# A change to a kernel

A Trainium2 kernel in raw Bass for eight cores. Each change is traced through the code before it is run; then its result is given, and at the end why.

## The inputs

From the reference program:

~~~python
kernel_name = 'mk_seq_postln_d1_jaxref_1024_c6b7c8'
~~~

The reference program's inputs, by name, type and shape, before any split over the cores:

~~~text
L0_attn_x: float32 [8, 2048, 1024]
L0_attn_Wq: float32 [1024, 1024]
L0_attn_bq: float32 [1024]
L0_attn_Wk: float32 [1024, 1024]
L0_attn_bk: float32 [1024]
L0_attn_Wv: float32 [1024, 1024]
L0_attn_bv: float32 [1024]
L0_attn_Wo: float32 [1024, 1024]
L0_attn_bo: float32 [1024]
L0_attn_Wrf: float32 [1, 16, 64, 64]
L0_ffn_base_W: float32 [1024, 1024]
L0_ffn_base_b: float32 [1024]
L0_ffn_disc_mu: float32 [8, 1024]
L0_ffn_disc_sigma: float32 [8, 1024]
L0_ffn_down_W: float32 [8, 1024, 64]
L0_ffn_down_b: float32 [8, 64]
L0_ffn_up_W: float32 [8, 64, 1024]
L0_ffn_up_b: float32 [8, 1024]
L0_ffn_conv_W: float32 [8, 1024, 1024]
L0_ffn_conv_b: float32 [8, 1024]
~~~

## The kernel

This version passes the check below. Parts that the changes do not touch are left out, as marked.

~~~python
from contextlib import ExitStack
import numpy as np
import concourse.bass as bass
import concourse.mybir as mybir
from concourse.bass_utils import run_bass_kernel_spmd
F32 = mybir.dt.float32
BF16 = mybir.dt.bfloat16
AF = mybir.ActivationFunctionType
ALU = mybir.AluOpType
AX = mybir.AxisListType
NCORES = 8
L = 2048
D = 1024
C = 8
LT = 16
# ... lines 16 to 24 left out
Y_MSTAT = 3072
Y_MCOLS = 3312
# ... lines 27 to 46 stand in the diff
        return nc.dram_tensor(name, shape, dt, kind="ExternalInput").ap()
    xT = din("xT", [128, C * L])
    xtok = din("xtok", [L, D])
    xtok_t = xtok.rearrange("(t p) d -> p t d", p=128)
    wq = din("wq", [128, C * D])
# ... lines 52 to 54 left out
    wbase = din("wbase", [128, C * D])
# ... lines 56 to 61 left out
    convb = din("convb", [E, D])
    identb = din("identb", [128, 128])
    negmask = din("negmask", [128, 128])
    onesf = din("onesf", [128, 128], F32)
# ... lines 66 to 72 stand in the diff
        def sb(name, shape, dt=BF16):
            return ctx.enter_context(nc.sbuf_tensor(name, shape, dt))
        def pst(name):
            return ctx.enter_context(nc.psum_tensor(name, [128, 512], F32))
        xt = sb("xt", [128, 16384])
        xr = sb("xr", [128, 16384])
        ekr = sb("ekr", [128, 16384])
        w1 = sb("w1", [128, 8192])
        w2 = sb("w2", [128, 8192])
        w3 = sb("w3", [128, 8192])
        w4 = sb("w4", [128, 8192])
        yt = sb("yt", [128, 8192])
        gt = sb("gt", [128, 8192])
        kring = sb("kring", [128, 3072])
        nring = sb("nring", [128, 1024])
        w0pb = sb("w0pb", [128, C * 128])
        smallsb = sb("smallsb", [128, 152], F32)
        identb_s = sb("identb_s", [128, 128])
        negmask_s = sb("negmask_s", [128, 128])
        onesf_s = sb("onesf_s", [128, 128], F32)
        blk1_s = sb("blk1_s", [128, 128], F32)
        pidx_s = sb("pidx_s", [128, 1], F32)
        eidx_s = sb("eidx_s", [128, 8], F32)
# ... lines 96 to 103 stand in the diff
        expidx = sb("expidx", [128, 1], mybir.dt.uint32)
        bdcol = sb("bdcol", [64, 1], F32)
        lnst = sb("lnst", [128, 80], F32)
        epscol = sb("epscol", [128, 1], F32)
# ... lines 108 to 110 left out
        mstat = yt.bitcast(F32)[:, Y_MSTAT:Y_MSTAT + 240]
        mcols = yt.bitcast(F32)[:, Y_MCOLS:Y_MCOLS + 16]
        lterm = yt.bitcast(F32)[:, Y_LTERM:Y_LTERM + 128]
# ... lines 114 to 122 stand in the diff
            return ctx.enter_context(nc.semaphore(name))
        d_const = sem("d_const")
# ... lines 125 to 129 left out
        d_xr = [sem(f"d_xr{i}") for i in range(4)]
        d_wv = sem("d_wv")
# ... lines 132 to 138 stand in the diff
        d_wct = [sem(f"d_wct{i}") for i in range(4)]
        d_wu = sem("d_wu")
# ... lines 141 to 145 left out
        dcol_mm = sem("dcol_mm")
        z_mm = sem("z_mm")
# ... lines 148 to 157 stand in the diff
        loss_mm = sem("loss_mm")
        m_mm = sem("m_mm")
        base_mm = sem("base_mm")
        h_mm = sem("h_mm")
        out_mm = sem("out_mm")
        k_ev = sem("k_ev")
# ... lines 164 to 170 stand in the diff
        lna = sem("lna")
        rsa = sem("rsa")
# ... lines 173 to 184 left out
        drow_ev = sem("drow_ev")
        dblk_ev = sem("dblk_ev")
# ... lines 187 to 201 stand in the diff
        e_ch = sem("e_ch")
# ... lines 203 to 206 left out
        st_ad = sem("st_ad")
# ... lines 208 to 211 left out
        phn = sem("phn")
# ... lines 213 to 217 left out
        def lnd(i):
# ... lines 219 to 240 stand in the diff
            return e[:, :, c * 128:c * 128 + 128]
# ... lines 242 to 245 left out
        def _(t):
            for i in range(33):
                if i < 32:
                    ltb, c = divmod(i, 8)
# ... lines 250 to 253 left out
                    elif c == 0:
                        t.wait_ge(d_xt[ltb - 1], 16)
                    for kc in range(C):
                        if i == 0 and kc % 2 == 0:
                            t.wait_ge(d_x0[kc // 2], 16)
                        mm = t.matmul(pb[i % 2][:, 0:512],
# ... lines 260 to 262 left out
                    mm.then_inc(k_mm, 1)
# ... lines 264 to 278 left out
            for g in range(16):
# ... lines 280 to 282 left out
                for lt in range(LT):
                    if g == 0 and lt % 4 == 0:
                        t.wait_ge(d_xr[lt // 4], 16)
                    mm = t.matmul(pb[g % 4][:, 0:512],
# ... lines 287 to 289 left out
                mm.then_inc(y_mm, 1)
                if g == 1:
                    t.wait_ge(acc_a, 24)
                    t.wait_ge(d_const, 80)
                    for c in range(C):
                        mm = t.matmul(pb[4][:, c:c + 1], acc[:, c * 128:c * 128 + 128],
                                      onesf_s[:, 0:1], start=True, stop=True)
                    mm.then_inc(dcol_mm, 1)
# ... lines 298 to 301 left out
                if g == 5:
                    t.wait_ge(d_ch, 5)
                    t.wait_ge(d_ident, 16)
                    for c in range(C):
                        t.matmul(pb[6 + c // 4][0:1, (c % 4) * 128:(c % 4) * 128 + 128],
# ... lines 307 to 312 stand in the diff
            t.wait_ge(drow_ev, 1)
            t.wait_ge(y_ev, 16)
            for s in range(C + 1):
                if s < C:
                    if s >= 2:
                        t.wait_ge(nt_ev, s - 1)
                    for kc in range(C):
                        b = kc * 1024 + s * 128
                        t.matmul(pb[s % 2][:, 0:128], w3[:, b:b + 128], yt[:, b:b + 128],
                                 start=(kc == 0), stop=False)
                    t.matmul(pb[s % 2][:, 0:128], kring[0:1, s * 128:s * 128 + 128],
                             kring[0:1, 2048 + s * 128:2176 + s * 128],
                             start=False, stop=True).then_inc(n_mm, 1)
# ... lines 326 to 331 stand in the diff
                        o = pb[2 + 2 * (c % 2) + half][:, 0:512]
                        mm = t.matmul(o, nring[:, c * 128:c * 128 + 128],
                                      w4[:, c * 1024 + half * 512:c * 1024 + half * 512 + 512],
                                      start=True, stop=(c > 0))
                        if c == 0:
                            mm = t.matmul(o, dprow[:],
                                          kring[0:1, 1024 + half * 512:1536 + half * 512],
                                          start=False, stop=True)
                        mm.then_inc(g_mm, 1)
# ... lines 341 to 347 stand in the diff
                t.wait_ge(x2t_ev, lt + 1)
                base(lt, oh, bank, True).then_inc(base_mm, 1)
# ... lines 350 to 391 stand in the diff
                if g in BSTEP:
# ... lines 393 to 460 stand in the diff
            for ltb in range(4):
                if ltb >= 2:
                    t.wait_ge(h_ev, ltb - 1)
                for kc in range(C):
                    mm = t.matmul(pb[6 + ltb % 2][0:64, 0:512],
                                  w3[:, W3_WD + kc * 64:W3_WD + kc * 64 + 64],
# ... lines 467 to 475 stand in the diff
                if kc % 2 == 0:
                    t.wait_ge(d_wct[kc // 2], 16)
                for oh in range(2):
                    mm = t.matmul(pb[6 + oh][0:65, 0:512],
# ... lines 480 to 482 left out
            mm.then_inc(m_mm, 1)
            for i, lt in enumerate(LAST):
                if i >= 4:
                    t.wait_ge(o_ap, i - 3)
                for oh in range(2):
                    bank = pb[2 * (i % 4) + oh]
# ... lines 489 to 503 left out
        def _(a):
            a.preload_act_table_set("natural_log_exp_and_others")
            a.wait_ge(d_const, 80)
            for i in range(33):
                if i < 32:
# ... lines 509 to 511 left out
                    a.activation(kt(i), pb[i % 2][:, 0:512], AF.Identity,
                                 bias=smallsb[:, 8 + i % 8:9 + i % 8], scale=1.0).then_inc(k_ev, 1)
                if i >= 1:
                    n = i - 1
                    a.wait_ge(ek_mm, n + 1)
                    a.activation(ek4(n), pb[2 + n % 2][:].rearrange("p (j f) -> p j f", j=4),
                                 AF.Exp, bias=0.0, scale=1.0).then_inc(ek_ex, 1)
            for g in range(16):
                half, kc = divmod(g, 8)
                a.wait_ge(y_mm, g + 1)
                a.activation(yt[:, kc * 1024 + half * 512:kc * 1024 + half * 512 + 512],
                             pb[g % 4][:, 0:512], AF.Identity, bias=0.0,
                             scale=1.0).then_inc(y_ev, 1)
            for c in range(C):
                a.wait_ge(g_mm, 2 * c + 1)
                a.activation(gt[:, c * 1024:c * 1024 + 512], pb[2 + 2 * (c % 2)][:, 0:512],
# ... lines 528 to 533 stand in the diff
                    a.wait_ge(nma, lt + 1)
                    a.activation(xr[:, lt * 1024:lt * 1024 + 512], zst[lt % 3][:, 0:512],
                                 AF.Identity, bias=ls[:, 16:17], scale=ls[:, 15:16])
# ... lines 537 to 558 stand in the diff
                    a.wait_ge(aga, lt + 1)
                    a.activation(ls[:, 14:15], ls[:, 13:14], AF.Ln, bias=epscol[:],
                                 scale=1.0).then_inc(lna, 1)
# ... lines 562 to 574 stand in the diff
                a.activation(w3[0:64, W3_H + ltb * 512:W3_H + ltb * 512 + 512],
                             pb[6 + ltb % 2][0:64, 0:512], AF.Relu, bias=bdcol[:],
                             scale=1.0).then_inc(h_ev, 1)
            a.wait_ge(m_mm, 1)
            a.activation(w3[0:64, W3_MSEL:W3_MSEL + 512], pb[6][0:64, 0:512], AF.Identity,
                         bias=0.0, scale=1.0)
            a.activation(w3[0:64, W3_MSEL + 512:W3_MSEL + 1024], pb[7][0:64, 0:512],
                         AF.Identity, bias=0.0, scale=1.0).then_inc(m_ev, 1)
            for s in range(LT + 1):
                if s >= 1:
# ... lines 585 to 589 left out
                    for oh in range(2):
                        x = a.activation(zst[i % 3][:, oh * 512:oh * 512 + 512],
                                         pb[2 * (i % 4) + oh][:, 0:512], AF.Identity,
                                         bias=ls[:, 16:17], scale=ls[:, 15:16])
                    x.then_inc(o_ap, 1)
                if s < LT:
                    ls = lns(s)
                    a.wait_ge(agb, s + 1)
                    a.activation(ls[:, 14:15], ls[:, 13:14], AF.Ln, bias=epscol[:],
                                 scale=1.0).then_inc(lnb, 1)
                    a.wait_ge(lnb, s + 1)
                    a.activation(ls[:, 15:16], ls[:, 14:15], AF.Exp, bias=0.0,
                                 scale=-0.5).then_inc(rsb, 1)
        @blk.vector
# ... lines 604 to 609 stand in the diff
                    if i >= 3:
                        v.wait_ge(ek_mm, i - 2)
                    v.tensor_mul(k2(i), kt(i), kt(i)).then_inc(k2_sq, 1)
                if i >= 1:
# ... lines 614 to 617 left out
                    if n < 8:
                        v.tensor_reduce(a_c, ek4(n).rearrange("p j f -> p f j"), AX.X,
                                        ALU.add).then_inc(acc_r, 1)
                    else:
                        v.tensor_reduce(acct[n % 2], ek4(n).rearrange("p j f -> p f j"), AX.X,
                                        ALU.add).then_inc(acc_r, 1)
# ... lines 624 to 628 left out
            v.tensor_copy(dcol[:, 0:8], pb[4][:, 0:8]).then_inc(d_ch, 1)
            v.wait_ge(z_mm, 1)
            v.reciprocal(dcol[:, 8:16], pb[5][:, 0:8]).then_inc(d_ch, 1)
            v.wait_ge(d_ch, 2)
            v.tensor_mul(dcol[:, 16:24], dcol[:, 0:8], dcol[:, 8:16]).then_inc(d_ch, 1)
            v.wait_ge(d_ch, 3)
            v.tensor_scalar(dcol[:, 16:24], dcol[:, 16:24], EPS_ATTN, None,
                            ALU.add).then_inc(d_ch, 1)
            v.wait_ge(d_ch, 4)
            v.tensor_copy(dbf[:, 0:8], dcol[:, 0:8])
            v.tensor_copy(dbf[:, 8:16], dcol[:, 16:24]).then_inc(d_ch, 1)
            v.wait_ge(drow_mm, 1)
            v.tensor_copy(kring[0:1, 2048:2560], pb[6][0:1, 0:512])
# ... lines 642 to 651 stand in the diff
                    if c == 0:
                        v.wait_ge(v_nz, 1)
                    v.wait_ge(n_mm, c + 1)
                    v.tensor_scalar(nring[0:64, c * 128:c * 128 + 64], pb[c % 2][0:64, 0:64],
                                    dcol[0:64, 8 + c:9 + c], None, ALU.mult)
                    v.tensor_scalar(nring[64:128, c * 128 + 64:c * 128 + 128],
                                    pb[c % 2][64:128, 64:128], dcol[64:128, 8 + c:9 + c], None,
                                    ALU.mult).then_inc(nt_ev, 1)
                if s >= 1:
                    c = s - 1
# ... lines 662 to 693 stand in the diff
                if 0 <= lt < LT and odd == 0:
                    ls = lns(lt)
                    v.wait_ge(rsa, lt + 1)
                    v.scalar_tensor_tensor(ls[:, 16:17], ls[:, 12:13], -1.0, ls[:, 15:16],
                                           ALU.mult, ALU.mult).then_inc(nma, 1)
                n = g - S_ADD
                if 0 <= n < 32:
                    lt, half = divmod(n, 2)
                    z = zst[lt % 3][:, half * 512:half * 512 + 512]
                    ls = lns(lt)
                    v.wait_ge(wo_mm, n + 1)
                    if lt >= 3:
                        v.wait_ge(x2_ap, lt - 2)
                    v.tensor_add(z, pb[5 + half][:, 0:512],
                                 xr[:, lt * 1024 + half * 512:lt * 1024 + half * 512 + 512]
                                 ).then_inc(res_ad, 1)
                    v.wait_ge(res_ad, n + 1)
                    v.bn_stats(ls[:, half * 6:half * 6 + 6], z).then_inc(bna, 1)
# ... lines 712 to 757 stand in the diff
            x.then_inc(m_ch, 1)
            m3 = mcols.rearrange("p (c k) -> p c k", c=C)
            v.wait_ge(m_ch, 1)
            v.tensor_mul(mtmp[:, 0:8], m3[:, :, 0], m3[:, :, 0]).then_inc(m_ch, 1)
            v.wait_ge(m_ch, 2)
            v.tensor_add(m3[:, :, 1], m3[:, :, 1], mtmp[:, 0:8]).then_inc(m_ch, 1)
# ... lines 764 to 766 left out
            v.tensor_mul(lt4[:, 1], iv3[:, :, 1, :],
                         m3[:, :, 0:1].to_broadcast([128, C, 8])).then_inc(l_ch, 2)
            v.wait_ge(l_ch, 2)
            v.tensor_reduce(lsum[:, 0:8], lterm.rearrange("p (k e) -> p e k", e=8), AX.X,
# ... lines 771 to 778 stand in the diff
            v.tensor_scalar(pick[:, 8:16], pb[6][:, 0:8], pick[:, 0:1], None,
                            ALU.is_equal).then_inc(e_ch, 1)
            v.wait_ge(e_ch, 2)
            v.scalar_tensor_tensor(pick[:, 16:24], pick[:, 8:16], -8.0, eidx_s[:], ALU.mult,
                                   ALU.add).then_inc(e_ch, 1)
            v.wait_ge(e_ch, 3)
            v.tensor_reduce(pick[:, 24:25], pick[:, 16:24], AX.X, ALU.min).then_inc(e_ch, 1)
# ... lines 786 to 791 left out
            v.tensor_mul(pick[0:64, 8:16], smallsb[0:64, 144:152],
# ... lines 793 to 799 stand in the diff
            v.tensor_add(bb, bb, w3[64:65, W3_CB:W3_CB + 1024]).then_inc(v_cb, 1)
# ... lines 801 to 807 left out
            for s in range(LT + 1):
                if s < LT:
# ... lines 810 to 813 left out
                    if lt < NST:
                        v.tensor_add(b0[:, 0:512], b0[:, 0:512], zf[lt][:, 0:512])
                        v.tensor_add(b1[:, 0:512], b1[:, 0:512],
                                     zf[lt][:, 512:1024]).then_inc(z_ad, 1)
                        z_done += 1
                if s >= 1:
# ... lines 820 to 822 left out
                    v.scalar_tensor_tensor(ls[:, 16:17], ls[:, 12:13], -1.0, ls[:, 15:16],
                                           ALU.mult, ALU.mult).then_inc(nmb, 1)
# ... lines 825 to 835 left out
        def _(sp):
            for dst, ext in ((smallsb, smalls), (onesf_s, onesf), (blk1_s, blk1),
                             (pidx_s, pidx), (eidx_s, eidx)):
                sp.dma_start(dst[:], ext).then_inc(d_const, 16)
# ... lines 840 to 848 left out
        def _(g):
            g.dma_start(w1[:, 0:1024], wk[:, 0:1024]).then_inc(d_wk[0], 16)
# ... lines 851 to 858 left out
            for i in range(1, 4):
                g.dma_start(xt[:, i * 4096:(i + 1) * 4096], xT[:, i * 4096:(i + 1) * 4096]
                            ).then_inc(d_xt[i - 1], 16)
            g.dma_start(identb_s[:], identb).then_inc(d_ident, 16)
# ... lines 863 to 876 stand in the diff
                g.wait_ge(rden, n + 1)
                g.tensor_mul(phi(n), phi(n), rd(n)).then_inc(phn, 1)
            by_row = bass.IndirectOffsetOnAxis(ap=rowidx[:, 0:1], axis=0)
            g.wait_ge(wo_mm, 32)
# ... lines 881 to 892 left out
def _chunkT(wT):
    m = wT.shape[1]
    return np.ascontiguousarray(
        wT.reshape(8, 128, m).transpose(1, 0, 2).reshape(128, 8 * m))
def prep_inputs(inp):
    f32 = np.float32
    Wq = np.asarray(inp["L0_attn_Wq"], f32)
# ... lines 900 to 902 left out
    Wrf = np.asarray(inp["L0_attn_Wrf"], f32)
# ... lines 904 to 910 stand in the diff
    shared["wo"] = _chunkT(Wo.T)
    shared["wbase"] = _chunkT(baseW.T)
# ... lines 913 to 956 left out
    shared["pidx"] = np.arange(128, dtype=f32).reshape(128, 1)
    shared["eidx"] = np.tile(np.arange(8, 16, dtype=f32), (128, 1))
    b1 = np.zeros((128, 128), f32)
# ... lines 960 to 971 stand in the diff
        m["xT"] = np.ascontiguousarray(
            x[b].T.reshape(8, 128, 4, 512).transpose(1, 2, 0, 3).reshape(128, 16384))
        m["xtok"] = np.ascontiguousarray(x[b])
# ... lines 975 to 981 left out
~~~

## The check

Each version is built for the chip and then run in the instruction-level simulator with its race detector on. The run must end, and the outputs must be finite and agree with the reference within bounds. A version can fail by a data race, a semaphore race, a deadlock, NaN or inf, wrong values, a read of memory that it has not written, or a refusal by the build. The simulator fills memory that was never written with NaN and refuses most reads of bytes that still belong to an earlier tile.

## Change 1, to the kernel above

~~~diff
--- before.py
+++ after.py
@@ -27,20 +27,21 @@
 Y_LTERM = 3328
 Y_DISC = 3456
 Y_MTMP = 3648
-S_TOK = 1
-S_FT = 10
-S_DEN = 11
-S_WO = 20
-S_ADD = 21
-S_RS = 22
-S_AP = 23
-S_X2T = 24
+S_EX = 1
+S_T = 2
+S_DEN = 3
+S_LN = 4
+S_WO = 7
+S_ADD = 8
+S_RS = 9
+S_AP = 10
+S_X2T = 11
 NSTEP = S_X2T + 31
-NST = 7
-HELD = (7, 8, 9)
-LAST = [7, 8, 9, 0, 10, 1, 11, 2, 12, 3, 13, 4, 14, 5, 15, 6]
+NST = 6
+HELD = (6, 7, 8)
+LAST = [6, 7, 8, 0, 9, 1, 10, 2, 11, 3, 12, 13, 4, 14, 15, 5]
 PART = (3, 7, 11, 14, 15)
-BSTEP = [33, 37, 42, 44, 45, 47, 49, 50, 52, 53]
+BSTEP = [33, 34, 35, 36, 37, 38, 39, 40]
 def build_program():
     nc = bass.Bass("TRN2", target_bir_lowering=False)
     def din(name, shape, dt=F32):
@@ -66,7 +67,6 @@
     pidx = din("pidx", [128, 1], F32)
     eidx = din("eidx", [128, 8], F32)
     blk1 = din("blk1", [128, 128], F32)
-    indhl = din("indhl", [32, C * 128])
     out = nc.dram_tensor("out", [L, D], F32, kind="ExternalOutput").ap()
     out_t = out.rearrange("(t p) d -> t p d", p=128)
     with ExitStack() as ctx:
@@ -96,8 +96,7 @@
         dcol = sb("dcol", [128, 24], F32)
         dbf = sb("dbf", [128, 16])
         dprow = sb("dprow", [1, 128])
-        mx = sb("mx", [128, 128], F32)
-        mxhl = sb("mxhl", [128, 256])
+        mx = sb("mx", [128, 24], F32)
         lsum = sb("lsum", [128, 16], F32)
         pick = sb("pick", [128, 32], F32)
         rowidx = sb("rowidx", [128, 1], mybir.dt.uint32)
@@ -114,9 +113,13 @@
         discw = yt.bitcast(F32)[:, Y_DISC:Y_DISC + 192]
         mtmp = yt.bitcast(F32)[:, Y_MTMP:Y_MTMP + 64]
         bb = w3.bitcast(F32)[64:65, W3_BB:W3_BB + 1024]
-        zf = [w2.bitcast(F32)[:, i * 1024:(i + 1) * 1024] for i in range(4)]
-        zf += [w4.bitcast(F32)[:, i * 1024:(i + 1) * 1024] for i in range(NST - 4)]
-        wc = ekr[:, 8192:16384]
+        zf = [w4.bitcast(F32)[:, i * 1024:(i + 1) * 1024] for i in range(4)]
+        zf += [ekr.bitcast(F32)[:, 4096 + i * 1024:5120 + i * 1024] for i in range(NST - 4)]
+        wc = ekr[:, 0:8192]
+        brow = ekr[0:64, 8192:9216]
+        btmp = ekr[32:33, 9216:10240]
+        ones33 = ekr[0:64, 10240:10368]
+        bq33 = gt[:, 4096:4624].rearrange("p (k c m) -> p k c m", k=2, c=C)
         pb = [pst(f"pb{i}") for i in range(8)]
         pbb = [p.bitcast(BF16) for p in pb]
         def sem(name):
@@ -132,7 +135,6 @@
         d_wq = sem("d_wq")
         d_wo = sem("d_wo")
         d_rows = sem("d_rows")
-        d_ind = sem("d_ind")
         d_wbase = sem("d_wbase")
         d_bb = sem("d_bb")
         d_wd = sem("d_wd")
@@ -148,10 +150,10 @@
         drow_mm = sem("drow_mm")
         n_mm = sem("n_mm")
         g_mm = sem("g_mm")
-        q_mm = sem("q_mm")
+        a_mm = sem("a_mm")
+        b_mm = sem("b_mm")
         s_mm = sem("s_mm")
-        mxt_mm = sem("mxt_mm")
-        st_mm = sem("st_mm")
+        t_mm = sem("t_mm")
         den_mm = sem("den_mm")
         wo_mm = sem("wo_mm")
         x2t_mm = sem("x2t_mm")
@@ -164,7 +166,8 @@
         ek_ex = sem("ek_ex")
         y_ev = sem("y_ev")
         g_eva = sem("g_eva")
-        q_ev = sem("q_ev")
+        t_ev = sem("t_ev")
+        x2t_ev = sem("x2t_ev")
         eq_ex = sem("eq_ex")
         den_ln = sem("den_ln")
         rden = sem("rden")
@@ -187,15 +190,17 @@
         nt_ev = sem("nt_ev")
         g_evv = sem("g_evv")
         v_disc = sem("v_disc")
+        b_col = sem("b_col")
+        a_ev = sem("a_ev")
+        b_z = sem("b_z")
+        b_hi = sem("b_hi")
+        b_ev = sem("b_ev")
         mx_rd = sem("mx_rd")
-        mx_hi = sem("mx_hi")
-        mx_lo = sem("mx_lo")
-        shf_ev = sem("shf_ev")
+        sub_ad = sem("sub_ad")
         res_ad = sem("res_ad")
         bna = sem("bna")
         aga = sem("aga")
         nma = sem("nma")
-        x2t_ev = sem("x2t_ev")
         mst_bn = sem("mst_bn")
         m_ch = sem("m_ch")
         l_ch = sem("l_ch")
@@ -219,22 +224,19 @@
             return kring.bitcast(F32)[:, (i % 2) * 512:(i % 2) * 512 + 512]
         def rd(i):
             return kring[:, 2048 + (i % 2) * 512:2560 + (i % 2) * 512]
-        def shf(ltb):
-            return nring[0:32, (ltb % 2) * 512:(ltb % 2) * 512 + 512]
-        def qt(i):
-            return ekr[:, (i % 12) * 512:(i % 12) * 512 + 512]
         def phi(i):
-            return ekr[:, 6144 + (i % 18) * 512:6656 + (i % 18) * 512]
+            return ekr[:, (i % 8) * 512:(i % 8) * 512 + 512]
+        def eqr(i):
+            return ekr[:, 4096 + (i % 3) * 512:4608 + (i % 3) * 512]
+        def subr(i):
+            return ekr.bitcast(F32)[:, 2816 + (i % 2) * 512:3328 + (i % 2) * 512]
         def dblk(c):
-            return ekr[:, 15360 + c * 128:15488 + c * 128]
+            return nring[:, c * 128:c * 128 + 128]
         def w0(c):
             return w0pb[:, c * 128:c * 128 + 128]
         def x2t(lt, kc):
             b = (lt // 4) * 4096 + kc * 512 + (lt % 4) * 128
             return xt[:, b:b + 128]
-        def mxpart(ltb, part):
-            m = mxhl[:, (ltb % 2) * 128:(ltb % 2) * 128 + 128]
-            return m.rearrange("p (j x) -> p j x", j=4)[:, :, part * 16:part * 16 + 16]
         def ek4(i):
             ltb, c = divmod(i, 8)
             e = ekr[:, ltb * 4096:ltb * 4096 + 4096].rearrange("p (j f) -> p j f", j=4)
@@ -307,6 +309,26 @@
                                  dbf[:, c:c + 1], identb_s[:], start=True, stop=True)
                     t.matmul(pb[4][0:1, 128:256], dbf[:, 8:9], identb_s[:], start=True,
                              stop=True).then_inc(drow_mm, 1)
+                if g >= 8:
+                    for i in (2 * g - 16, 2 * g - 15):
+                        qk, qh = divmod(i, 2)
+                        if i == 0:
+                            t.wait_ge(d_wq, 16)
+                            t.wait_ge(drow_ev, 1)
+                        if i >= 2:
+                            t.wait_ge(a_ev, i - 1)
+                        for j in range(4):
+                            wb = (qh * 4 + j) * 1024 + qk * 128
+                            mm = t.matmul(pb[6 + i % 2][:, j * 128:j * 128 + 128],
+                                          w2[:, wb:wb + 128], w0(qh * 4 + j), start=True,
+                                          stop=True)
+                        mm.then_inc(a_mm, 1)
+            t.wait_ge(b_col, 4)
+            for c in range(C):
+                o = pb[4 + c // 4][0:33, (c % 4) * 128:(c % 4) * 128 + 128]
+                t.matmul(o, bq33[:, 0, c, :], w0(c), start=True, stop=False)
+                mm = t.matmul(o, bq33[:, 1, c, :], w0(c), start=False, stop=True)
+            mm.then_inc(b_mm, 1)
             t.wait_ge(d_wv, 16)
             t.wait_ge(d_wo, 16)
             t.wait_ge(d_rows, 16)
@@ -326,6 +348,8 @@
                 if s >= 1:
                     c = s - 1
                     t.wait_ge(nt_ev, c + 1)
+                    if c == 1:
+                        t.wait_ge(b_ev, 1)
                     for half in range(2):
                         if c >= 2:
                             t.wait_ge((g_eva, g_evv)[half], c - 1)
@@ -341,7 +365,7 @@
             def base(lt, oh, bank, alone):
                 for kc in range(C):
                     wb = kc * 1024 + oh * 512
-                    mm = t.matmul(bank[:, 0:512], x2t(lt, kc), w1[:, wb:wb + 512],
+                    mm = t.matmul(bank[:, 0:512], x2t(lt, kc), w2[:, wb:wb + 512],
                                   start=(kc == 0), stop=(alone and kc == C - 1))
                 return mm
             def base_aside(lt, oh, bank):
@@ -350,42 +374,41 @@
             for g in range(NSTEP):
                 n = g
                 if n < 32:
-                    ltb, c = divmod(n, 8)
+                    lt, half = divmod(n, 2)
                     if n == 0:
-                        t.wait_ge(d_wq, 16)
+                        t.wait_ge(a_ev, 16)
                         t.wait_ge(nt_ev, 8)
                     if n >= 2:
-                        t.wait_ge(q_ev, n - 1)
+                        t.wait_ge(sub_ad, n - 1)
                     for kc in range(C):
-                        wb = kc * 1024 + c * 128
-                        xb = ltb * 4096 + kc * 512
-                        mm = t.matmul(pb[n % 2][:, 0:512], w2[:, wb:wb + 128],
-                                      xt[:, xb:xb + 512], start=(kc == 0), stop=(kc == C - 1))
-                    mm.then_inc(q_mm, 1)
-                n = g - S_TOK
+                        wb = kc * 1024 + half * 512
+                        t.matmul(pb[n % 2][:, 0:512], x2t(lt, kc), w1[:, wb:wb + 512],
+                                 start=(kc == 0), stop=False)
+                    t.matmul(pb[n % 2][:, 0:512], ones33[0:33, :],
+                             brow[0:33, half * 512:half * 512 + 512], start=False,
+                             stop=True).then_inc(s_mm, 1)
+                n = g - S_T
                 if 0 <= n < 32:
-                    t.wait_ge(q_ev, n + 1)
+                    t.wait_ge(eq_ex, n + 1)
                     if n == 0:
                         t.wait_ge(g_eva, 8)
                         t.wait_ge(g_evv, 8)
-                    if n >= 1:
-                        t.wait_ge(mx_rd, n)
+                    if n >= 2:
+                        t.wait_ge(t_ev, n - 1)
                     for j in range(4):
-                        mm = t.matmul(pb[2][:, j * 128:j * 128 + 128],
-                                      qt(n)[:, j * 128:j * 128 + 128], w0(n % 8), start=True,
-                                      stop=True)
-                    mm.then_inc(s_mm, 1)
+                        b = j * 128
+                        mm = t.transpose(pbb[2 + n % 2][:, b:b + 128], eqr(n)[:, j * 128:j * 128 + 128],
+                                         identb_s[:])
+                    mm.then_inc(t_mm, 1)
                 n = g - S_WO
                 if 0 <= n < 32:
                     lt, half = divmod(n, 2)
-                    if n % 8 == 0:
-                        t.wait_ge(phn, n + 8)
+                    t.wait_ge(phn, 2 * lt + 2)
                     if n >= 2:
                         t.wait_ge(res_ad, n - 1)
                     for c in range(C):
                         mm = t.matmul(pb[5 + half][:, 0:512],
-                                      phi((lt // 4) * 8 + c)[:, (lt % 4) * 128:
-                                                             (lt % 4) * 128 + 128],
+                                      phi(2 * lt + c // 4)[:, (c % 4) * 128:(c % 4) * 128 + 128],
                                       gt[:, c * 1024 + half * 512:c * 1024 + half * 512 + 512],
                                       start=(c == 0), stop=(c == C - 1))
                     mm.then_inc(wo_mm, 1)
@@ -393,68 +416,50 @@
                     i = BSTEP.index(g)
                     if i == 0:
                         t.wait_ge(d_wbase, 16)
-                        t.wait_ge(q_ev, 32)
+                        t.wait_ge(sub_ad, 32)
                     if i >= 2:
                         t.wait_ge(st_ad, i - 1)
                     base_aside(i // 2, i % 2, pb[i % 2])
-                if g % 8 == 1 and 9 <= g <= 33:
-                    ltb = (g - 9) // 8
-                    t.wait_ge(mx_lo, ltb + 1)
-                    if g > S_X2T:
-                        t.wait_ge(x2t_ev, (g - S_X2T - 1) // 2 + 1)
-                    for j in range(4):
-                        b = (ltb % 2) * 128 + j * 32
-                        mm = t.transpose(pbb[7][0:32, j * 128:j * 128 + 128], mxhl[:, b:b + 32],
-                                         identb_s[:])
-                    mm.then_inc(mxt_mm, 1)
                 n = g - S_DEN
                 if 0 <= n < 32:
                     if n == 0:
                         t.wait_ge(dblk_ev, 1)
-                    t.wait_ge(eq_ex, n + 1)
+                    t.wait_ge(t_ev, n + 1)
                     if n >= 1:
                         t.wait_ge(den_ln, n)
-                    t.matmul(pb[4][:, 0:512], dblk(n % 8), phi(n), start=True,
-                             stop=True).then_inc(den_mm, 1)
-                n = g - S_FT
-                if 0 <= n < 32:
-                    ltb, c = divmod(n, 8)
-                    if n == 0:
-                        t.wait_ge(d_ind, 16)
-                    if c == 0:
-                        t.wait_ge(shf_ev, ltb + 1)
-                    if n >= 1:
-                        t.wait_ge(eq_ex, n)
-                    t.matmul(pb[3][:, 0:512], w0(c), qt(n), start=True, stop=False)
-                    t.matmul(pb[3][:, 0:512], w3[0:32, c * 128:c * 128 + 128], shf(ltb),
-                             start=False, stop=True).then_inc(st_mm, 1)
+                    for j in range(4):
+                        mm = t.matmul(pb[4][:, j * 128:j * 128 + 128], dblk((n % 2) * 4 + j),
+                                      phi(n)[:, j * 128:j * 128 + 128], start=True, stop=True)
+                    mm.then_inc(den_mm, 1)
                 if g == NSTEP - 1:
-                    t.wait_ge(mx_rd, 32)
-                    base_aside(5, 0, pb[2])
+                    t.wait_ge(t_ev, 32)
+                    base_aside(4, 0, pb[2])
                 if g >= S_X2T and (g - S_X2T) % 2 == 0:
                     lt = (g - S_X2T) // 2
                     t.wait_ge(x2_ap, lt + 1)
                     if lt >= 1:
                         t.wait_ge(x2t_ev, lt)
-                    t.wait_ge(shf_ev, min(4, (g - 1) // 8))
                     for c in range(C):
                         mm = t.transpose(pbb[7][:, c * 128:c * 128 + 128],
                                          xr[:, lt * 1024 + c * 128:lt * 1024 + c * 128 + 128],
                                          identb_s[:])
                     mm.then_inc(x2t_mm, 1)
-            t.wait_ge(eq_ex, 32)
-            base_aside(5, 1, pb[3])
+            def held(i, oh):
+                base(HELD[i], oh, pb[2 * i + oh], False)
+            base_aside(4, 1, pb[3])
             t.wait_ge(den_ln, 32)
-            base_aside(6, 0, pb[4])
+            base_aside(5, 0, pb[4])
             t.wait_ge(res_ad, 32)
+            base_aside(5, 1, pb[5])
+            t.wait_ge(st_ad, 8)
+            held(0, 0)
             t.wait_ge(l_ch, 4)
             t.matmul(pb[6][:, 0:8], onesf_s[:], lsum[:, 0:8], start=True,
                      stop=True).then_inc(loss_mm, 1)
-            base_aside(6, 1, pb[5])
-            for i, n_st in ((0, 10), (1, 12)):
-                t.wait_ge(st_ad, n_st)
-                for oh in range(2):
-                    base(HELD[i], oh, pb[2 * i + oh], False)
+            held(0, 1)
+            t.wait_ge(st_ad, 10)
+            held(1, 0)
+            held(1, 1)
             t.wait_ge(d_wd, 16)
             t.wait_ge(e_ch, 2)
             t.wait_ge(x2t_ev, 16)
@@ -467,9 +472,9 @@
                                   xt[:, ltb * 4096 + kc * 512:ltb * 4096 + kc * 512 + 512],
                                   start=(kc == 0), stop=(kc == C - 1))
                 mm.then_inc(h_mm, 1)
-            t.wait_ge(st_ad, 14)
-            for oh in range(2):
-                base(HELD[2], oh, pb[4 + oh], False)
+            t.wait_ge(st_ad, 12)
+            held(2, 0)
+            held(2, 1)
             t.wait_ge(d_wu, 16)
             t.wait_ge(h_ev, 4)
             for kc in range(C):
@@ -528,6 +533,21 @@
                              AF.Identity, bias=0.0, scale=1.0).then_inc(g_eva, 1)
             a.wait_ge(v_eps, 1)
             for g in range(NSTEP):
+                n = g - S_LN
+                if 0 <= n < 32:
+                    a.wait_ge(den_mm, n + 1)
+                    a.activation(lnd(n), pb[4][:, 0:512], AF.Ln, bias=0.0,
+                                 scale=1.0).then_inc(den_ln, 1)
+                    a.wait_ge(den_ln, n + 1)
+                    if n >= 2:
+                        a.wait_ge(phn, n - 1)
+                    a.activation(rd(n), lnd(n), AF.Exp, bias=0.0, scale=-1.0).then_inc(rden, 1)
+                n = g - S_EX
+                if 0 <= n < 32:
+                    a.wait_ge(sub_ad, n + 1)
+                    if n >= 3:
+                        a.wait_ge(t_mm, n - 2)
+                    a.activation(eqr(n), subr(n), AF.Exp, bias=0.0, scale=1.0).then_inc(eq_ex, 1)
                 lt, odd = divmod(g - S_AP, 2)
                 if 0 <= lt < LT and odd == 0:
                     ls = lns(lt)
@@ -537,22 +557,13 @@
                     a.activation(xr[:, lt * 1024 + 512:lt * 1024 + 1024],
                                  zst[lt % 3][:, 512:1024], AF.Identity, bias=ls[:, 16:17],
                                  scale=ls[:, 15:16]).then_inc(x2_ap, 1)
-                n = g
-                if n < 32:
-                    a.wait_ge(q_mm, n + 1)
-                    if n >= 12:
-                        a.wait_ge(st_mm, n - 11)
-                    a.activation(qt(n), pb[n % 2][:, 0:512], AF.Identity,
-                                 bias=smallsb[:, n % 8:n % 8 + 1], scale=1.0).then_inc(q_ev, 1)
-                n = g - S_DEN
+                n = g - S_T
                 if 0 <= n < 32:
-                    a.wait_ge(den_mm, n + 1)
-                    a.activation(lnd(n), pb[4][:, 0:512], AF.Ln, bias=0.0,
-                                 scale=1.0).then_inc(den_ln, 1)
-                    a.wait_ge(den_ln, n + 1)
-                    if n >= 2:
-                        a.wait_ge(phn, n - 1)
-                    a.activation(rd(n), lnd(n), AF.Exp, bias=0.0, scale=-1.0).then_inc(rden, 1)
+                    a.wait_ge(t_mm, n + 1)
+                    if n >= 8:
+                        a.wait_ge(wo_mm, (n - 8) // 2 * 2 + 2)
+                    a.activation(phi(n), pbb[2 + n % 2][:, 0:512],
+                                 AF.Identity, bias=0.0, scale=1.0).then_inc(t_ev, 1)
                 lt, odd = divmod(g - S_RS, 2)
                 if 0 <= lt < LT and odd == 0:
                     ls = lns(lt)
@@ -562,13 +573,14 @@
                     a.wait_ge(lna, lt + 1)
                     a.activation(ls[:, 15:16], ls[:, 14:15], AF.Exp, bias=0.0,
                                  scale=-0.5).then_inc(rsa, 1)
-                n = g - S_FT
-                if 0 <= n < 32:
-                    a.wait_ge(st_mm, n + 1)
-                    if n >= 18:
-                        a.wait_ge(wo_mm, (n - 18) // 8 * 8 + 8)
-                    a.activation(phi(n), pb[3][:, 0:512], AF.Exp, bias=0.0,
-                                 scale=1.0).then_inc(eq_ex, 1)
+                lt, odd = divmod(g - S_X2T, 2)
+                if 0 <= lt < LT and odd == 0:
+                    a.wait_ge(x2t_mm, lt + 1)
+                    a.activation(
+                        xt[:, (lt // 4) * 4096:(lt // 4) * 4096 + 4096].rearrange(
+                            "p (c l) -> p c l", c=C)[:, :, (lt % 4) * 128:(lt % 4) * 128 + 128],
+                        pbb[7][:].rearrange("p (c l) -> p c l", c=C), AF.Identity, bias=0.0,
+                        scale=1.0).then_inc(x2t_ev, 1)
             a.wait_ge(v_bd, 3)
             for ltb in range(4):
                 a.wait_ge(h_mm, ltb + 1)
@@ -604,6 +616,14 @@
         def _(v):
             v.memset(epscol[:], EPS_LN).then_inc(v_eps, 1)
             v.memset(nring[:], 0.0).then_inc(v_nz, 1)
+            v.memset(gt[:, 4096:4624], 0.0).then_inc(b_col, 1)
+            v.wait_ge(d_const, 80)
+            v.wait_ge(b_col, 1)
+            v.tensor_copy(bq33[:, 0, :, 0], smallsb[:, 0:8]).then_inc(b_col, 1)
+            v.tensor_copy(bq33[:, 0, :, 32], smallsb[:, 0:8])
+            v.wait_ge(b_col, 2)
+            v.tensor_sub(bq33[:, 1, :, 0], smallsb[:, 0:8], bq33[:, 0, :, 0]).then_inc(b_col, 1)
+            v.tensor_sub(bq33[:, 1, :, 32], smallsb[:, 0:8], bq33[:, 0, :, 0]).then_inc(b_col, 1)
             for i in range(33):
                 if i < 32:
                     v.wait_ge(k_ev, i + 1)
@@ -642,10 +662,23 @@
             v.tensor_copy(kring[0:1, 2560:3072], pb[7][0:1, 0:512])
             v.tensor_scalar(dprow[:], pb[4][0:1, 128:256], 0.5, None,
                             ALU.mult).then_inc(drow_ev, 1)
+            for i in range(16):
+                v.wait_ge(a_mm, i + 1)
+                v.tensor_copy(w1[:, i * 512:i * 512 + 512], pb[6 + i % 2][:, 0:512]).then_inc(a_ev, 1)
             v.wait_ge(y_mm, 16)
-            for c in range(C):
-                x = v.tensor_scalar(dblk(c), blk1_s[:], dcol[:, 16 + c:17 + c], None, ALU.mult)
-            x.then_inc(dblk_ev, 1)
+            v.memset(brow, 0.0)
+            v.memset(ones33, 1.0).then_inc(b_z, 1)
+            v.wait_ge(b_mm, 1)
+            v.wait_ge(b_z, 1)
+            for half in range(2):
+                v.tensor_copy(brow[0:1, half * 512:half * 512 + 512], pb[4 + half][0:1, 0:512])
+                x = v.tensor_copy(btmp[:, half * 512:half * 512 + 512], pb[4 + half][32:33, 0:512])
+            x.then_inc(b_hi, 1)
+            v.wait_ge(b_hi, 1)
+            for half in range(2):
+                x = v.tensor_sub(brow[32:33, half * 512:half * 512 + 512], pb[4 + half][32:33, 0:512],
+                                 btmp[:, half * 512:half * 512 + 512])
+            x.then_inc(b_ev, 1)
             for s in range(C + 1):
                 if s < C:
                     c = s
@@ -662,32 +695,43 @@
                     v.wait_ge(g_mm, 2 * c + 2)
                     v.tensor_copy(gt[:, c * 1024 + 512:c * 1024 + 1024],
                                   pb[3 + 2 * (c % 2)][:, 0:512]).then_inc(g_evv, 1)
-            v.wait_ge(d_const, 80)
+            v.wait_ge(g_mm, 16)
+            for c in range(C):
+                x = v.tensor_scalar(dblk(c), blk1_s[:], dcol[:, 16 + c:17 + c], None, ALU.mult)
+            x.then_inc(dblk_ev, 1)
+            def loss_weights():
+                v.wait_ge(d_const, 80)
+                mu3 = smallsb[:, 16:80].rearrange("p (c e) -> p c e", c=C)
+                sg3 = smallsb[:, 80:144].rearrange("p (c e) -> p c e", c=C)
+                mi3 = mtmp.rearrange("p (c e) -> p c e", c=C)
+                v.tensor_mul(iv3[:, :, 0, :], sg3, sg3).then_inc(v_disc, 1)
+                v.wait_ge(v_disc, 1)
+                v.reciprocal(iv3[:, :, 0, :], iv3[:, :, 0, :]).then_inc(v_disc, 1)
+                v.wait_ge(v_disc, 2)
+                v.tensor_mul(mi3, mu3, iv3[:, :, 0, :]).then_inc(v_disc, 1)
+                v.wait_ge(v_disc, 3)
+                v.tensor_mul(iv3[:, :, 2, :], mu3, mi3).then_inc(v_disc, 1)
+                v.tensor_scalar(iv3[:, :, 1, :], mi3, -2.0 / 1024.0, None, ALU.mult)
+                v.wait_ge(v_disc, 4)
+                v.tensor_scalar(iv3[:, :, 0, :], iv3[:, :, 0, :], 1.0 / 1024.0, None, ALU.mult)
+                v.tensor_reduce(lsum[:, 8:16], iv3[:, :, 2, :].rearrange("p c e -> p e c"), AX.X,
+                                ALU.add).then_inc(v_disc, 1)
+                v.wait_ge(v_disc, 5)
+                v.tensor_scalar(lsum[:, 8:16], lsum[:, 8:16], 1.0 / 1024.0, None,
+                                ALU.mult).then_inc(v_disc, 1)
             iv3 = discw.rearrange("p (c k e) -> p c k e", c=C, k=3)
-            mu3 = smallsb[:, 16:80].rearrange("p (c e) -> p c e", c=C)
-            sg3 = smallsb[:, 80:144].rearrange("p (c e) -> p c e", c=C)
-            mi3 = mtmp.rearrange("p (c e) -> p c e", c=C)
-            v.tensor_mul(iv3[:, :, 0, :], sg3, sg3).then_inc(v_disc, 1)
-            v.wait_ge(v_disc, 1)
-            v.reciprocal(iv3[:, :, 0, :], iv3[:, :, 0, :]).then_inc(v_disc, 1)
-            v.wait_ge(v_disc, 2)
-            v.tensor_mul(mi3, mu3, iv3[:, :, 0, :]).then_inc(v_disc, 1)
-            v.wait_ge(v_disc, 3)
-            v.tensor_mul(iv3[:, :, 2, :], mu3, mi3).then_inc(v_disc, 1)
-            v.tensor_scalar(iv3[:, :, 1, :], mi3, -2.0 / 1024.0, None, ALU.mult)
-            v.wait_ge(v_disc, 4)
-            v.tensor_scalar(iv3[:, :, 0, :], iv3[:, :, 0, :], 1.0 / 1024.0, None, ALU.mult)
-            v.tensor_reduce(lsum[:, 8:16], iv3[:, :, 2, :].rearrange("p c e -> p e c"), AX.X,
-                            ALU.add).then_inc(v_disc, 1)
-            v.wait_ge(v_disc, 5)
-            v.tensor_scalar(lsum[:, 8:16], lsum[:, 8:16], 1.0 / 1024.0, None,
-                            ALU.mult).then_inc(v_disc, 1)
             def half_aside(i, b):
                 lt, oh = divmod(i, 2)
                 v.wait_ge(base_mm, i + 1)
                 v.tensor_add(zf[lt][:, oh * 512:oh * 512 + 512], pb[b][:, 0:512],
                              xr[:, lt * 1024 + oh * 512:lt * 1024 + oh * 512 + 512]
                              ).then_inc(st_ad, 1)
+            def moment(c, q):
+                lo = PART[q - 1] + 1 if q else 0
+                b = (lo // 4) * 4096 + c * 512 + (lo % 4) * 128
+                v.wait_ge(x2t_ev, PART[q] + 1)
+                v.bn_stats(mstat[:, c * 30 + q * 6:c * 30 + q * 6 + 6],
+                           xt[:, b:b + (PART[q] + 1 - lo) * 128]).then_inc(mst_bn, 1)
             pending = []
             for g in range(NSTEP):
                 lt, odd = divmod(g - S_AP, 2)
@@ -712,46 +756,31 @@
                     if half == 1:
                         v.wait_ge(bna, n + 1)
                         v.bn_aggr(ls[:, 12:14], ls[:, 0:12]).then_inc(aga, 1)
-                n = g - S_TOK
-                if 0 <= n < 32:
-                    ltb, c = divmod(n, 8)
-                    m = mx[:, (ltb % 2) * 64:(ltb % 2) * 64 + 64]
-                    m4 = m.rearrange("p (j c h) -> p j c h", j=4, c=C)
+                n = g
+                if n < 32:
+                    m = mx[:, (n % 3) * 8:(n % 3) * 8 + 8]
+                    s3 = pb[n % 2][:].rearrange("p (h f) -> p h f", h=8)
                     v.wait_ge(s_mm, n + 1)
-                    v.tensor_reduce(m4[:, :, c, :],
-                                    pb[2][:].rearrange("p (j h f) -> p j h f", j=4, h=2), AX.X,
-                                    ALU.max, negate=True).then_inc(mx_rd, 1)
-                    if c == 7:
-                        m3 = m.rearrange("p (j x) -> p j x", j=4)
-                        v.wait_ge(mx_rd, n + 1)
-                        if ltb >= 2:
-                            v.wait_ge(mxt_mm, ltb - 1)
-                        v.tensor_copy(mxpart(ltb, 0), m3).then_inc(mx_hi, 1)
-                        v.wait_ge(mx_hi, ltb + 1)
-                        v.tensor_sub(mxpart(ltb, 1), m3, mxpart(ltb, 0)).then_inc(mx_lo, 1)
-                if g % 8 == 1 and 9 <= g <= 33:
-                    ltb = (g - 9) // 8
-                    v.wait_ge(mxt_mm, ltb + 1)
-                    v.tensor_copy(shf(ltb), pbb[7][0:32, 0:512]).then_inc(shf_ev, 1)
-                lt, odd = divmod(g - S_X2T, 2)
+                    v.tensor_reduce(m, s3, AX.X, ALU.max, negate=True).then_inc(mx_rd, 1)
+                    v.wait_ge(mx_rd, n + 1)
+                    if n >= 2:
+                        v.wait_ge(eq_ex, n - 1)
+                    v.tensor_add(subr(n).rearrange("p (h f) -> p h f", h=8), s3,
+                                 m.unsqueeze(2).to_broadcast([128, 8, 64])).then_inc(sub_ad, 1)
+                if g == 2:
+                    loss_weights()
+                lt, odd = divmod(g - S_X2T - 1, 2)
                 if 0 <= lt < LT and odd == 0:
-                    v.wait_ge(x2t_mm, lt + 1)
-                    v.tensor_copy(
-                        xt[:, (lt // 4) * 4096:(lt // 4) * 4096 + 4096].rearrange(
-                            "p (c l) -> p c l", c=C)[:, :, (lt % 4) * 128:(lt % 4) * 128 + 128],
-                        pbb[7][:].rearrange("p (c l) -> p c l", c=C)).then_inc(x2t_ev, 1)
                     if lt in PART:
                         pending.extend((c, PART.index(lt)) for c in range(C))
-                n = len(pending) if g >= NSTEP - 2 else 1
+                n = len(pending) if g >= NSTEP - 1 else 1
                 for c, q in pending[:n]:
-                    lo = PART[q - 1] + 1 if q else 0
-                    b = (lo // 4) * 4096 + c * 512 + (lo % 4) * 128
-                    v.wait_ge(x2t_ev, PART[q] + 1)
-                    v.bn_stats(mstat[:, c * 30 + q * 6:c * 30 + q * 6 + 6],
-                               xt[:, b:b + (PART[q] + 1 - lo) * 128]).then_inc(mst_bn, 1)
+                    moment(c, q)
                 del pending[:n]
-                if g - 1 in BSTEP and g < NSTEP - 1:
+                if g - 1 in BSTEP:
                     half_aside(BSTEP.index(g - 1), BSTEP.index(g - 1) % 2)
+            for c in range(C):
+                moment(c, len(PART) - 1)
             v.wait_ge(mst_bn, 40)
             for c in range(C):
                 x = v.bn_aggr(mcols[:, c * 2:c * 2 + 2], mstat[:, c * 30:c * 30 + 30])
@@ -771,8 +800,8 @@
                             ALU.add).then_inc(l_ch, 1)
             v.wait_ge(l_ch, 3)
             v.tensor_add(lsum[:, 0:8], lsum[:, 0:8], lsum[:, 8:16]).then_inc(l_ch, 1)
-            half_aside(9, 1)
-            half_aside(10, 2)
+            half_aside(8, 2)
+            half_aside(9, 3)
             v.wait_ge(loss_mm, 1)
             v.tensor_reduce(pick[:, 0:1], pb[6][:, 0:8], AX.X, ALU.min).then_inc(e_ch, 1)
             v.wait_ge(e_ch, 1)
@@ -793,7 +822,7 @@
                          pick[0:64, 0:8]).then_inc(v_bd, 1)
             v.wait_ge(v_bd, 2)
             v.tensor_reduce(bdcol[:], pick[0:64, 8:16], AX.X, ALU.add).then_inc(v_bd, 1)
-            for i, b in ((11, 3), (12, 4), (13, 5)):
+            for i, b in ((10, 4), (11, 5)):
                 half_aside(i, b)
             v.wait_ge(d_cb, 16)
             v.wait_ge(d_bb, 16)
@@ -863,14 +892,14 @@
             for i in range(4):
                 g.dma_start(xr[:, i * 4096:(i + 1) * 4096].rearrange("p (t d) -> p t d", t=4),
                             xtok_t[:, i * 4:(i + 1) * 4, :]).then_inc(d_xr[i], 16)
+            g.dma_start(w2[:], wq).then_inc(d_wq, 16)
             g.dma_start(w3[:], wv).then_inc(d_wv, 16)
             g.dma_start(w4[:], wo).then_inc(d_wo, 16)
-            g.dma_start(w2[:], wq).then_inc(d_wq, 16)
             g.wait_ge(ek_mm, 32)
             g.dma_start(kring[0:1, 0:2048], rows3[0:1, 0:2048]).then_inc(d_rows, 16)
-            g.dma_start(w1[:], wbase).then_inc(d_wbase, 16)
+            g.wait_ge(a_mm, 16)
+            g.dma_start(w2[:], wbase).then_inc(d_wbase, 16)
             g.wait_ge(n_mm, 8)
-            g.dma_start(w3[0:32, 0:1024], indhl).then_inc(d_ind, 16)
             g.memset(w3[64:65, W3_H:W3_H + 2048], 1.0).then_inc(g_hone, 1)
             g.wait_ge(g_hone, 1)
             for n in range(32):
@@ -904,7 +933,8 @@
     baseW = np.asarray(inp["L0_ffn_base_W"], f32)
     x = np.asarray(inp["L0_attn_x"], f32)
     shared = {}
-    shared["wq"] = _chunkT(Wq.T)
+    shared["wq"] = np.ascontiguousarray(
+        Wq.reshape(8, 128, 1024).transpose(1, 0, 2).reshape(128, 8192))
     shared["wk"] = np.ascontiguousarray(
         Wk.T.reshape(8, 128, 8, 128).transpose(1, 2, 0, 3).reshape(128, 8192))
     shared["wv"] = _chunkT(Wv.T)
@@ -960,12 +990,6 @@
     b1[0:64, 0:64] = 1.0
     b1[64:128, 64:128] = 1.0
     shared["blk1"] = b1
-    ind = np.zeros((32, 8, 128), f32)
-    for c in range(8):
-        for h in range(2):
-            ind[2 * c + h, c, h * 64:h * 64 + 64] = 1.0
-            ind[16 + 2 * c + h, c, h * 64:h * 64 + 64] = 1.0
-    shared["indhl"] = ind.reshape(32, 1024)
     in_maps = []
     for b in range(NCORES):
         m = dict(shared)
~~~

### Trace

1. Diff, in order.
 - Constants: step offsets shrink and NSTEP = 11+31 = 42; NST = 6; HELD, LAST and BSTEP (33..40) change.
 - `indhl`, `mxhl` go; `mx` is [128,24]; `zf` moves to `w4` and `ekr`, `wc` to `ekr[:,0:8192]`; `brow`, `btmp`, `ones33`, `bq33` are new views.
 - Semaphores swap; rings `phi`, `eqr`, `subr`, `dblk` are redefined.
 - PE: products A of Wq and w0 (pb6/7, into `w1`), bias row (pb4/5), then a score, transpose, den, wo pipeline; the base tail is renumbered.
 - ACT: Ln, Exp, phi copy and x2t copy. DVE: bias setup, A evacuation, max/subtract, moved loss weights, moments.
 - Pool: `wq` loads earlier and `wbase` goes to `w2`. Host: `wq` layout.

2. Space in `ekr` (16384 bf16). phi is 0..4096, eqr 4096..5632, subr F32 2816..3840 = bf16 5632..7680, brow 8192..9216, btmp 9216..10240, ones33 10240..10368. These are disjoint. zf[4..5] covers bf16 8192..12288, over brow and ones33. Is it written while scores still read them? zf[4] is first written by `half_aside(8, 2)`, after the loop, on `base_mm` 9. PE issues that after the score with `s_mm` 32, and matmuls complete in program order by the Trainium skill's TensorE page. Closed.

3. A product. w2 holds chunk rows of Wq, so `lhsT = w2[:, (qh*4+j)*1024+qk*128]` is [dout, din] and the result is [din, feature]. i = 2qk+qh lands at `w1[:, i*512]`, which is qk*1024+qh*512. The score reads `kc*1024 + half*512`: the same. Writing w1 over wk follows every K matmul in PE order. Banks 6/7 held the drow result; `drow_ev` 1 is awaited at i = 0, and `a_ev >= i-1` frees tile i-2. At i=15 it needs 14, which covers i=13.

4. Bias. b_col goes 1 (memset), 2 (copy), 3 and 4 (subs), and PE awaits 4. The uncounted column-32 copy stands ahead of the subs on DVE's FIFO queue, so 4 covers it. `bq33` takes gt 4096..4624 = 2*8*33 = 528. Its later overwrite by gt evacuation c=4 waits for g_mm, after b_mm on PE. Whether earlier aliases use gt there is in left-out lines; the printed ones show none. Rows 0 and 32 of pb4/5 receive hi+lo. DVE copies row 0 to brow, row 32 to btmp, waits `b_hi`, and subtracts: row 32 is the rounding residue. Rows 1..31 are zero by the memset under `b_z`. PE's next write to pb4/5 is g at c=1, guarded by `b_ev` 1. The read of `brow[0:33]` therefore meets written bytes. Each sub has only one PSUM input.

5. Weights. `wbase` into w2 waits for a_mm 16, the last w2 read as wq. The base matmuls wait for d_wbase at BSTEP entry 0. zf[0..3] in w4 overwrites wo; its last reader is g_mm 16, awaited by DVE before dblk. dblk in nring also comes after that wait, so the nring operand of g is finished. `blk1_s` is covered by the new early `d_const` 80.

6. Rings. Score n reuses pb[n%2] after sub_ad n-1, meaning n-2 is consumed. subr n waits for eq_ex n-1 (n-2 read). eqr n waits for t_mm n-2 (n-3 read, three slots). Transpose n waits for t_ev n-1. phi n=8 waits for wo_mm 2, n=9 also 2, n=31 needs (23//2)*2+2 = 24: phi 23 belongs to lt 11, whose products are 22 and 23. All exact. Do T's first writes to pb2/3 meet gt evacuation? n=0 waits for g_eva and g_evv 8, and the same PE point precedes den in pb4 and wo in pb5/6.

7. Layout. eqr block j of n = 2lt+half transposes to phi(n)[:, j*128], chunk half*4+j. wo reads `phi(2*lt + c//4)` at (c%4)*128, and den uses dblk((n%2)*4+j). Agreement holds. Reduction over h=8, f=64 gives one maximum per token and head, exponentiated below zero.

8. Deadlock, by steps. PE DEN n at step n+3 waits for den_ln n, made by ACT LN(n-1) at step n+3, first in that step. ACT's step n+2 needs t_mm and x2t_mm from PE step n+2, already issued, and aga from DVE step n+2. DVE step g needs s_mm g+1, first on PE step g, which needs only sub_ad g-1. ACT RS at 2lt+9 waits for aga from DVE 2lt+9, which needs wo_mm 2lt+2 from PE 2lt+8; that needs phn 2lt+2 via LN at ACT 2lt+5. nma at DVE 2lt+10 needs rsa from ACT 2lt+9. No cycle. Step 41: X2T lt=15 needs x2_ap 16 from ACT step 40; BSTEP 40 waits for st_ad 6, added at DVE step 39.

9. x2t overwrites xt, which the scores now read per token tile. Tile lt's scores run at steps 2lt and 2lt+1; x2t_mm comes at 2lt+11 on the same PE queue. Ordered. The whole pb7 is 1024 bf16, copied into eight blocks of 128.

10. Moments. PART entries 3, 7, 11, 14 enter pending at 2lt+12 = 18, 26, 34, 40. Entry 15 would come at 42, past the loop; the extra loop supplies its eight. 32+8 = 40 matches `mst_bn` 40, and step 41 flushes the rest. `loss_weights` runs at step 2, after the yt matmuls.

11. Tail. base_aside i=8..11 uses pb2, pb3, pb4, pb5, guarded by t_ev 32, den_ln 32 and res_ad 32; DVE consumes the same banks in order. held(0,*) needs st_ad 8, held(1) 10, held(2) 12. DVE reaches 10 before loss_mm, and 12 after v_bd, while PE reaches held(2) after h. held 6..8 needs x2t_ev 9; PE has already waited for 15. LAST lists all sixteen tiles.

12. wc's load lines are left out. Old wc overlapped phi too, and Pool shows `g.wait_ge(wo_mm, 32)` ahead of left-out lines; that value would also imply phi, eqr and subr are done. Nothing printed contradicts this.

13. Weighing. No printed line opens a fault. The riskiest new access is the in-place reuse of `ekr` by the short phi ring, closed by `a.wait_ge(wo_mm, (n - 8) // 2 * 2 + 2)`. What remains open is the left-out wc load and gt aliases. The forecast is that the check is met.

Verdict before the run: it passes the check (chance of passing: 80 in 100).

### Result

The version passed the check. It also gave the right result on a Trainium2 chip.

## Why change 1 passed

A near version failed with a data race:

~~~text
PsumBankConflict: PSUM bank conflict (core 0): Activation READ(pb3) and the earlier PE WRITE(pb3) both use PSUM bank 3, partitions 0-31, and nothing orders them: the earlier instruction is PE instruction #1000 and engine Activation is only synchronized with PE instructions through #987.
Prior Instruction I-1231 :  PE Matmult out=[dt.bfloat16@pb3_set+896:[[1024, 128], [1, 128]]] in=[dt.bfloat16@identb_s_set:[[128, 128], [1, 128]], dt.bfloat16@ekr_set+4992:[[16384, 128], [1, 128]]] start_tensor_calc=True stop_tensor_calc=True is_transpose=True tile_size=(128, 128) tile_position=(0, 0)  update:S[t_mm]++1
[cut]
~~~

From that version to this one (the hunks that bear on the fault; 2 others are left out):

~~~diff
--- before.py
+++ after.py
@@ -379,13 +379,11 @@
                         t.wait_ge(a_ev, 16)
                         t.wait_ge(nt_ev, 8)
-                    if n == 2:
-                        t.wait_ge(g_eva, 8)
-                    if n >= 3:
-                        t.wait_ge(sub_ad, n - 2)
+                    if n >= 2:
+                        t.wait_ge(sub_ad, n - 1)
                     for kc in range(C):
                         wb = kc * 1024 + half * 512
-                        t.matmul(pb[n % 3][:, 0:512], x2t(lt, kc), w1[:, wb:wb + 512],
+                        t.matmul(pb[n % 2][:, 0:512], x2t(lt, kc), w1[:, wb:wb + 512],
                                  start=(kc == 0), stop=False)
-                    t.matmul(pb[n % 3][:, 0:512], ones33[0:33, :],
+                    t.matmul(pb[n % 2][:, 0:512], ones33[0:33, :],
                              brow[0:33, half * 512:half * 512 + 512], start=False,
                              stop=True).then_inc(s_mm, 1)
@@ -394,10 +392,11 @@
                     t.wait_ge(eq_ex, n + 1)
                     if n == 0:
+                        t.wait_ge(g_eva, 8)
                         t.wait_ge(g_evv, 8)
                     if n >= 2:
                         t.wait_ge(t_ev, n - 1)
                     for j in range(4):
-                        b = (n % 2) * 512 + j * 128
-                        mm = t.transpose(pbb[3][:, b:b + 128], eqr(n)[:, j * 128:j * 128 + 128],
+                        b = j * 128
+                        mm = t.transpose(pbb[2 + n % 2][:, b:b + 128], eqr(n)[:, j * 128:j * 128 + 128],
                                          identb_s[:])
                     mm.then_inc(t_mm, 1)
@@ -564,5 +563,5 @@
                     if n >= 8:
                         a.wait_ge(wo_mm, (n - 8) // 2 * 2 + 2)
-                    a.activation(phi(n), pbb[3][:, (n % 2) * 512:(n % 2) * 512 + 512],
+                    a.activation(phi(n), pbb[2 + n % 2][:, 0:512],
                                  AF.Identity, bias=0.0, scale=1.0).then_inc(t_ev, 1)
                 lt, odd = divmod(g - S_RS, 2)
@@ -761,5 +760,5 @@
                 if n < 32:
                     m = mx[:, (n % 3) * 8:(n % 3) * 8 + 8]
-                    s3 = pb[n % 3][:].rearrange("p (h f) -> p h f", h=8)
+                    s3 = pb[n % 2][:].rearrange("p (h f) -> p h f", h=8)
                     v.wait_ge(s_mm, n + 1)
                     v.tensor_reduce(m, s3, AX.X, ALU.max, negate=True).then_inc(mx_rd, 1)
~~~

The easiest place to break is the hand-off from PE to Activation in the transpose stage. Transpose `n` may issue while Activation still copies transpose `n-1`, because `t.wait_ge(t_ev, n - 1)` only proves that `n-2` was copied, and it starts at `n >= 2`. That depth is safe only if neighbours use different banks. Here `pbb[2 + n % 2]`, on both the writing and the reading side, alternates pb2 and pb3.

The near version kept the same wait but put both parities in `pbb[3]`, at columns `(n % 2) * 512`. Its message fits: `pb3_set+896` is 512+3*128, so odd `n` and `j=3`; `ekr_set+4992` is 4096+512+384, so `n % 3 == 1`. From the last transpose of `n=0` to that of `n=1` PE issues 9 score matmuls and 4 transposes: 987+13=1000. The pair is therefore likely Activation's copy of `n=0` against PE's transpose of `n=1`.

The deciding rule, from the message and the Trainium skill's PSUM page, counts bank and quadrant, so disjoint columns do not help. pb2 became free because scores went from `pb[n % 3]` to `pb[n % 2]`, with the wait tightened to `sub_ad, n - 1`. The near version on a chip: not run; the page says such overlaps raise an error.

The trace in hindsight. The forecast was right. Step 6 decided it: "Transpose n waits for t_ev n-1" is the right count, though the step does not say that `n` and `n-1` fall in different banks, which is what makes the wait enough. It does check the first writes to pb2 and pb3 against the gt evacuation. Step 13 put the greatest risk in the phi ring of `ekr`, while the near version broke in PSUM. Step 12 rested on left-out lines for the load of `wc`, and step 4 on unseen gt aliases; the passing check settles both for the simulator, and the right result on a chip agrees.

To carry over. When a PE-to-Activation stage is double-buffered in PSUM and the wait frees only the buffer two trips back, check that neighbouring trips use different banks, since two column halves of one bank on the same partitions still conflict.
